# A change to a kernel

A Trainium2 kernel in raw Bass. Each change is traced through the code before it is run; then its result is given, and at the end why.

## The inputs

From the reference program:

~~~python
kernel_name = 'mk_seq_preln_d1_jaxref_r8_34bab7'
~~~

The reference program's inputs, by name, type and shape:

~~~text
L0_attn_x: float32 [2, 2048, 128]
L0_attn_in_W: float32 [128, 128]
L0_attn_in_b: float32 [128]
L0_attn_log_dt: float32 [128]
L0_attn_C: float32 [128, 32, 2]
L0_attn_log_A_real: float32 [128, 32]
L0_attn_A_imag: float32 [128, 32]
L0_attn_D_skip: float32 [128]
L0_attn_glu_W: float32 [256, 128]
L0_attn_glu_b: float32 [256]
L0_attn_out_W: float32 [128, 128]
L0_attn_out_b: float32 [128]
L0_ffn_router_w: float32 [128, 14]
L0_ffn_rms_w: float32 [14, 128]
L0_ffn_w1: float32 [14, 128, 256]
L0_ffn_w2: float32 [14, 256, 128]
L0_ffn_rms_w_s: float32 [2, 128]
L0_ffn_w1_s: float32 [2, 128, 256]
L0_ffn_w2_s: float32 [2, 256, 128]
~~~

## The kernel

This version passes the check below. Parts that the changes do not touch are left out, as marked.

~~~python
from contextlib import ExitStack
import numpy as np
import concourse.bass as bass
from concourse import mybir
F32 = mybir.dt.float32
U32 = mybir.dt.uint32
ALU = mybir.AluOpType
ACT = mybir.ActivationFunctionType
AX = mybir.AxisListType
P = 128
LN_EPS = 1e-5
RMS_EPS = 1.1920929e-07
PI = float(np.pi)
MAGIC = 12582912.0
LOG2E = float(np.log2(np.e))
LN2_HI = 0.693359375
LN2_LO = float(np.log(2.0) - 0.693359375)
TWO_PI = 6.2831850
FACT = [1.0, 1.0, 2.0, 6.0, 24.0, 120.0, 720.0, 5040.0, 40320.0, 362880.0]
def build_kernel(nc, x, in_w, in_b, log_dt, c_par, log_a, a_imag, d_skip, glu_w, glu_b,
                 out_w, out_b, router_w, rms_w, w1, w2, rms_ws, w1s, w2s, out):
    B, L, D = x.shape
    N = a_imag.shape[1]
    NT = B * L // P
    NC = L // P
    NPAIR = D // 2
    NG, HG = 4, D // 4
    PG = HG // 2
    NX = D // 4
    E, ES, HID = w1.shape[0], w1s.shape[0], w1.shape[2]
    EA, HC = E + ES, HID // P
    TOKENS = B * L
    ROUTES = 2 * TOKENS
    STEP = 6
    NBLK = -(-(ROUTES // P + E - 1) // STEP) * STEP
    UNROLL = 2 * STEP
    LOOPS = (NBLK - STEP) // UNROLL
    LOADS = NBLK - STEP + UNROLL
    RB = TOKENS // P + 1
    NULL = E * RB
    NROW = (NULL + 1) * P
    ROW = D + 2
    NOWHERE = 1 << 20
    CH = NT // 4
    TILES = 4
    RSQRT_SEED = float(0x5F1FFFF9)
    SH_FIRST, SH_FILL, SH_LOOP = 18, 2, 2
    SH_BASE = SH_FIRST + SH_FILL
    WOVEN = 8
    SP_PADS = E - 4
    IN_BANKS, OUT_BANKS = (2, 0, 6), (3, 4, 5)
    HALF = NC // 2
# ... lines 53 to 55 left out
    with ctx:
        def sb(name, shape, dt=F32):
            return ctx.enter_context(nc.sbuf_tensor(name, shape, dt))
        def sem(name):
            return ctx.enter_context(nc.semaphore(name))
        bank = [ctx.enter_context(nc.psum_tensor(f"bank{i}", [P, 512], F32)) for i in range(8)]
# ... lines 62 to 110 left out
        yl = area[:, 0:8192].rearrange("p (k i d) -> p k i d", k=2, i=NT)
        ident = sb("ident", [P, P])
        exch = sb("exch", [P, P])
        srow = sb("srow", [P, 1])
# ... lines 115 to 121 left out
        wnat = v2[:, NPAIR - 4:NPAIR, :]
        wT = sb("wT", [P, 4, P])
        p33 = sb("p33", [P, N + 1])
        z33 = sb("z33", [P, N + 1])
# ... lines 126 to 183 left out
        xs_dram = nc.dram_tensor("xs_dram", [NROW, ROW], F32, kind="Internal")
        y_dram = nc.dram_tensor("y_dram", [ROUTES, D], F32, kind="Internal")
        ab_dram = nc.dram_tensor("ab_dram", [D, 2 * N], F32, kind="Internal")
        kp_dram = nc.dram_tensor("kp_dram", [NG * P, 256], F32, kind="Internal")
# ... lines 188 to 227 left out
        q_ps = sem("q_ps")
# ... lines 229 to 244 left out
        y_dve = sem("y_dve")
        y_ready = sem("y_ready")
        xinit_ready = sem("xinit_ready")
        ew_in = sem("ew_in")
# ... lines 249 to 305 left out
        def in_bank(u_):
            if WOVEN <= u_ < SH_FIRST:
                return IN_BANKS[(u_ - WOVEN) % 3]
            return {WOVEN - 3: 2, WOVEN - 1: 3}.get(u_, 6)
        def out_bank(u_):
            return OUT_BANKS[(u_ - WOVEN) // 4] if u_ >= WOVEN else 5 if u_ >= WOVEN - 3 else 7
        def out_at(u_):
            return P * ((u_ - WOVEN) % 4) if u_ >= WOVEN else P * (u_ - (WOVEN - 3)) if u_ >= WOVEN - 3 else P + P * (u_ % 2)
        x_tok = x.rearrange("b (c p) d -> p (b c) d", p=P)
        y_tok = y_dram.ap().rearrange("(k p i) d -> p k i d", p=P, k=2)
        def table_product(engine, g, r):
            return engine.tensor_tensor(v1[:, g * HG:(g + 1) * HG, r], mag[:, g].rearrange("p (h n) -> p h n", h=HG),
                                        trig[g][:, r].rearrange("p (h n) -> p h n", h=HG), ALU.mult)
        def state_copy(k, r, lo, hi):
            m, e = k // 2, k % 2
            dst = s_bd[64 * e + 32 * r:64 * e + 32 * r + 32, m::2, e, :].rearrange("p x (b c) -> p x b c", b=B)
            src = st[32 * k:32 * k + 32, r].rearrange("p x (b c) -> p x b c", b=B)
            return dst[:, :, :, lo + 1:hi + 1], src[:, :, :, lo:hi]
        def y_tiles(i):
            return y_sb[:, :, 16 * i:16 * i + 16].rearrange("p c (x k) -> p c x k", k=4)
        block = ctx.enter_context(nc.Block())
        @block.sync
        def _(sp):
# ... lines 329 to 332 left out
            def load_x(g):
                sp.dma_start(x_sb[:, 8 * g:8 * g + 8, :], x_tok[:, 8 * g:8 * g + 8, :]).then_inc(x_in[g], 16)
# ... lines 335 to 343 left out
            for b in range(4):
                sp.dma_start(dskip[32 * b:32 * b + 8, :], d_skip.rearrange("(g b r) -> b r g", g=NG, b=4)[b],
                             allow_slow_non_contiguous=True).then_inc(dskip_in, 16)
            for g in range(NG):
                if g == 0:
# ... lines 349 to 376 left out
            def block_places(first, n):
                _, places = nc.values_load_multi_w_load_instructions(
                    btab[0:1, bass.ds(first, n)], engines=[mybir.EngineType.SP], min_val=0, max_val=NULL)
                return places
            def load_rows(first, z0, n=4):
                load_blocks(block_places(first, n), z0)
            def load_blocks(places, z0):
                for z, r in enumerate(places, z0):
                    sp.dma_start(xs[:, z, :], xs_rows[:, bass.ds(r, 1), :]
                                 .rearrange("p b c -> p (b c)")).then_inc(xs_in[z], 16)
# ... lines 387 to 390 left out
            def written(k, least):
                _, counts = nc.values_load_multi_w_load_instructions(
                    ltab[0:1, k], engines=[mybir.EngineType.SP], min_val=32 * (least // UNROLL), max_val=32 * (LOOPS + 1))
                return counts
# ... lines 395 to 428 left out
        def _(pool):
            g_ = nc.gpsimd
            steps = [0]
            def link(ins):
                steps[0] += 1
                ins.then_inc(pool_step, 1)
                pool.wait_ge(pool_step, steps[0])
            link(g_.memset(ident[:], 0.0))
            link(g_.affine_select(out=ident[:], in_=ident[:], compare_op=ALU.not_equal, fill=1.0,
                                  base=0, pattern=[[-1, P]], channel_multiplier=1))
            link(g_.memset(exch[:], 0.0))
            link(g_.affine_select(out=exch[:], in_=exch[:], compare_op=ALU.not_equal, fill=1.0,
                                  base=-(P - 1), pattern=[[1, P]], channel_multiplier=1))
            link(g_.iota(srow[:], pattern=[[0, 1]], base=0, channel_multiplier=1,
                         allow_small_or_imprecise_dtypes=True))
            g_.memset(halfpi[:], PI / 2)
            link(g_.memset(zero[:], 0.0))
# ... lines 446 to 503 left out
            link(g_.affine_select(out=upper, in_=ones, compare_op=ALU.is_gt, fill=0.0,
                                  base=0, pattern=[[1, P]], channel_multiplier=-1))
            g_.iota(iota_e, pattern=[[1, E]], base=0, channel_multiplier=0, allow_small_or_imprecise_dtypes=True)
            g_.iota(region, pattern=[[RB * P, E]], base=0, channel_multiplier=0,
                    allow_small_or_imprecise_dtypes=True).then_inc(iota_ready, 1)
            pool.wait_ge(y_ps, 1)
            pool.wait_ge(b_in, 48)
# ... lines 511 to 518 left out
            pool.wait_ge(t0_ps, NG)
            g_.iota(seen[:, :, 0], pattern=[[RB, E]], base=0, channel_multiplier=0, allow_small_or_imprecise_dtypes=True)
            link(g_.memset(first, 1.0))
            g_.memset(first[:, :, 0:1], 0.0).then_inc(iota_ready, 1)
# ... lines 523 to 536 left out
            def send_block(z):
                pool.indirect_dma_start(out=y_dram.ap(), out_offset=bass.IndirectOffsetOnAxis(ap=ybi[:, z:z + 1].bitcast(U32), axis=0),
                                        in_=yb[:, z, :], in_offset=None, bounds_check=last_row,
                                        oob_is_err=False).then_inc(yb_out[z // 2], 16)
# ... lines 541 to 549 left out
        def _(dve):
            v = nc.vector
            steps = [0]
            def link(ins):
                steps[0] += 1
                ins.then_inc(dve_step, 1)
                dve.wait_ge(dve_step, steps[0])
# ... lines 557 to 586 left out
            def ln_stats(g):
                dve.wait_ge(x_in[g], 16)
                for i in range(8 * g, 8 * g + 8):
                    last = v.bn_stats(stats[:, i, :], x_sb[:, i, :])
                link(last)
# ... lines 592 to 627 left out
            def evict_u(i):
                dve.wait_ge(u_ps, i + 1)
                for c in range(4):
                    last = v.scalar_tensor_tensor(out=u[:, :, 4 * i + c], in0=bank[(i + 2) % 8][:, P * c:P * c + P],
                                                  scalar=rstdr[:, 4 * i + c:4 * i + c + 1], in1=inb_bc[:],
                                                  op0=ALU.mult, op1=ALU.add)
                last.then_inc(u_ready, 1)
            def products(g):
                dve.wait_ge(mag_ready, g + 1)
                dve.wait_ge(trig_ready, g + 1)
                table_product(v, g, 0).then_inc(v1_dve, 1)
                table_product(v, g, 1).then_inc(v1_dve, 1)
# ... lines 640 to 667 left out
            def weigh_states(g):
                dve.wait_ge(b_ps, g + 1)
                x_ = slice(8 * g, 8 * g + 8)
                shape = [P, 2, 8, NT]
                own = bank[g][:].rearrange("p (r x c) -> p r x c", r=2, x=8)
                cross = rnd[:, 512 * (g % 2):512 * (g % 2) + 512].rearrange("p (r x c) -> p r x c", r=2, x=8)
                v.tensor_tensor(st[:, :, x_], lw[:, 1:3, x_].unsqueeze(3).broadcast_to(shape), own, ALU.mult)
                link(v.tensor_tensor(cross, lw[:, 5, x_].unsqueeze(1).unsqueeze(3).broadcast_to(shape), own[:, ::-1], ALU.mult))
                v.tensor_tensor(st[:, :, x_], st[:, :, x_], cross, ALU.add).then_inc(st_dve, 1)
# ... lines 677 to 705 left out
            def glu(c):
                dve.wait_ge(ga_ready, c + 1)
                dve.wait_ge(sg_ready, c + 1)
                if c >= 2:
                    dve.wait_ge(o_ps, c - 1)
                v.scalar_tensor_tensor(out=aT[:, c % 2], in0=sg[:, c % 2], scalar=1.0, in1=ga[:, c % 2],
                                       op0=ALU.add, op1=ALU.mult).then_inc(aT_ready, 1)
            def over_experts(a):
                return a.unsqueeze(2).broadcast_to([P, TILES, E])
            after, nb, cnb, wgt = [x_[:] for x_ in e14]
            def gate_shared(u_):
                dve.wait_ge(tanh_ready, u_ + 1)
                z = half[u_ % 3].rearrange("p e m -> p (e m)")
                v.scalar_tensor_tensor(out=z, in0=z, scalar=1.0, in1=bank[in_bank(u_)][:],
                                       op0=ALU.add, op1=ALU.mult).then_inc(gated, 1)
            def add_group(u_, n):
                dve.wait_ge(so_ps, u_ + n)
                v.tensor_tensor(x_sb[:, u_:u_ + n], bank[out_bank(u_)][:, out_at(u_):out_at(u_) + P * n]
                                .rearrange("p (i d) -> p i d", i=n), x_sb[:, u_:u_ + n], ALU.add).then_inc(so_added, n)
# ... lines 725 to 833 left out
            def add_looped(u_):
                dve.wait_ge(so_ps, u_ + 1)
                row = x_sb[:, bass.ds(u_, 1), :].rearrange("p i d -> p (i d)")
                v.tensor_tensor(row, bank[7][:, P:P + D], row, ALU.add).then_inc(so_added, 1)
# ... lines 838 to 881 left out
            v.engine_nop().then_inc(yb_ready, 2)
            def fetch_weights(at, z):
                r = dve.value_load(etab[0:1, bass.ds(at, 1)], min_val=0, max_val=(E - 1) * HID)
                v.tensor_copy(wc[:, z % STEP], v1_flat.rearrange("p (w m) -> p w m", w=2)[:, :, bass.ds(r, HID)]).then_inc(wc_ready, 1)
            dve.wait_ge(w1_ready, CH)
# ... lines 887 to 897 left out
            def finish_pair(q, p):
                row = z = 2 * p % UNROLL
                dve.wait_ge(yb_ps, q + 4)
                v.tensor_copy(ybi[:, z:z + 2].bitcast(U32), xs[:, row:row + 2, D].bitcast(U32))
                v.tensor_tensor(yb[:, z:z + 2], bank[4 + p % 2][:, 0:2 * D].rearrange("p (j d) -> p j d", j=2),
                                xs[:, row:row + 2, D + 1:D + 2].broadcast_to([P, 2, D]), ALU.mult).then_inc(yb_ready, 2)
                for j in range(2):
                    fetch_weights(q * 2 + (STEP + j), z + j)
            def finish_again(q, p, sent):
                dve.wait_ge(yb_out[p], sent)
                finish_pair(q, p)
# ... lines 909 to 936 left out
        def _(act):
            a = nc.scalar
            steps = [0]
            def link(ins):
                steps[0] += 1
                ins.then_inc(act_step, 1)
                act.wait_ge(act_step, steps[0])
# ... lines 944 to 947 left out
            act.dma_start(outb_bc[:], out_b.partition_broadcast(P)).then_inc(b_in, 16)
            act.dma_start(glub[:], glu_b.rearrange("(c p) -> p c", p=P), allow_slow_non_contiguous=True).then_inc(b_in, 16)
            act.dma_start(rmsn[0:E, :], rms_w).then_inc(rms_in, 16)
            act.dma_start(rmsn[E:EA, :], rms_ws).then_inc(rms_in, 16)
            act.dma_start(rw[:], router_w).then_inc(rms_in, 16)
            def evict_xnT(i):
                act.wait_ge(xnT_ps, i + 1)
                if i >= 2:
                    act.wait_ge(u_ps, i - 1)
                a.copy(xnT[:, i % 2, :], bank[i % 2][:]).then_inc(xnT_ready, 1)
            act.wait_ge(const_ready, 1)
            act.wait_ge(wT_ps, 1)
            a.copy(wT[:, 0:3].rearrange("p c m -> p (c m)"), bank[4][:, 0:3 * P])
            a.activation(wT[:, 3], bank[4][:, 3 * P:4 * P], ACT.Copy, scale=0.5).then_inc(wT_ready, 1)
            def magnitude(g):
                act.wait_ge(abb_in[g], 16)
                a.activation(mag[:, g].rearrange("p (h n) -> p h n", h=HG), abb[g][:, :, 0:N], ACT.Exp,
                             scale=srow[:, 0:1]).then_inc(mag_ready, 1)
            def sines(g):
                act.wait_ge(arg_ready, g + 1)
                a.activation(trig[g][:, 1], trig[g][:, 1], ACT.Sin, scale=TWO_PI)
                a.activation(trig[g][:, 0], trig[g][:, 0], ACT.Sin, scale=-TWO_PI,
                             bias=halfpi[:]).then_inc(trig_ready, 1)
            for i in range(2):
                evict_xnT(i)
            act.wait_ge(ab_ready, 1)
            a.activation(mag128[:], ab[:, 0, :], ACT.Exp, scale=float(P))
            act.wait_ge(turns_ready, 1)
            a.activation(sn[:], fr[:], ACT.Sin, scale=TWO_PI)
            a.activation(cs128[:], frq[:, 1, :], ACT.Sin, scale=-TWO_PI, bias=halfpi[:])
            a.activation(sh[:], fr[:, 0, :], ACT.Sin, scale=TWO_PI / 2).then_inc(psin_ready, 1)
            for i in range(2, 5):
                evict_xnT(i)
            magnitude(0)
            evict_xnT(5)
            magnitude(1)
            evict_xnT(6)
            evict_xnT(7)
            act.wait_ge(rev_ps, 1)
            a.copy(rstdr[:], bank[1][:, 0:NT]).then_inc(rev_ready, 1)
            magnitude(2)
            magnitude(3)
            def evict_v2(g):
                for i in range(4 * g, 4 * g + 4):
                    act.wait_ge(v2_ps, i + 1)
                    a.copy(v2[:, 4 * i:4 * i + 4, :], bank[4 + i % 3][:]
                           .rearrange("p (q s) -> p q s", q=4)).then_inc(v2_act, 1)
            def evict_k(g):
                act.wait_ge(k_ps, g + 1)
                link(a.copy(ksb[:, g, 127:255], bank[7][:, 0:P]))
                a.activation(ksb[:, g, 127:128], bank[7][:, 0:1], ACT.Identity,
                             bias=dskip[:, g:g + 1]).then_inc(k_ready, 1)
                act.wait_ge(k_ready, g + 1)
                act.dma_start(kp_dram.ap()[g * P:(g + 1) * P, :], ksb[:, g, :]).then_inc(kp_out[g], 16)
            def add_norm(lo, hi):
                for i in range(lo, hi):
                    last = a.activation(x_sb[:, i, :], x_sb[:, i, :], ACT.Identity, bias=nmr[:, i:i + 1],
                                        scale=rs1p[:, i:i + 1])
                return last
            sines(0)
            sines(1)
            act.wait_ge(q_ps, 1)
            turned = bank[2][:, 0:P].rearrange("p (y q x) -> p y q x", y=2, q=2)
            a.copy(lw[:, 0:2, :], turned[:, :, 0])
            a.copy(lw[:, 3:6:2, :], turned[:, :, 1]).then_inc(lw_act, 1)
            a.copy(rmsT[:], bank[2][:, P:P + EA]).then_inc(rms_ready, 1)
            evict_v2(0)
            act.wait_ge(dskip_in, 64)
            act.wait_ge(ksb_zero, 1)
            evict_k(0)
            sines(2)
            evict_v2(1)
            sines(3)
            evict_k(1)
            act.wait_ge(scaled, 1)
            evict_v2(2)
            add_norm(0, 2)
            evict_k(2)
            evict_v2(3)
            add_norm(2, 4)
            evict_k(3)
            add_norm(4, 16)
            def copy_states(ks, lo, hi):
                for k in ks:
                    for r in range(2):
                        dst, src = state_copy(k, r, lo, hi)
                        last = a.copy(dst, src)
                return last
            act.wait_ge(sbd_zero, 1)
            add_norm(16, 23)
            act.wait_ge(mul_ready, 1)
            copy_states(range(4), 0, HALF)
            add_norm(23, 25).then_inc(x0_ready, 1)
            act.wait_ge(mul_ready, 2)
            copy_states((0, 2), HALF, NC - 1).then_inc(sbd_act, 1)
            a.activation(spare[:], zero[:], ACT.Gelu)
            act.wait_ge(t0_ps, NG)
            def gelu(i):
                act.wait_ge(y_ps, i + 1)
                a.activation(yq[:, 512 * i:512 * i + 512], bank[i][:], ACT.Gelu).then_inc(yq_ready, 1)
            gelu(0)
            for i in range(0, 8, 2):
                gelu(i + 1)
                if i + 2 < 8:
                    gelu(i + 2)
                act.wait_ge(yq_ps, i + 1)
                a.copy(y_tiles(i), bank[i][:].rearrange("p (x k c) -> p c x k", x=4, k=4)).then_inc(y_ready, 1)
            a.activation(spare[:], zero[:], ACT.Exp)
            def copy_yT(c):
                act.wait_ge(yT_ps, c + 1)
                if c >= 2:
                    act.wait_ge(ag_ps, c - 1)
                a.copy(yT[:, c % 2], bank[0][:]).then_inc(yT_ready, 1)
            def gate_glu(c):
                act.wait_ge(ag_ps, c + 1)
                if c >= 2:
                    act.wait_ge(aT_ready, c - 1)
                a.activation(ga[:, c % 2], bank[2][:], ACT.Identity, bias=glub[:, 0:1]).then_inc(ga_ready, 1)
                a.activation(sg[:, c % 2], bank[3][:], ACT.Tanh, bias=glubh[:], scale=0.5).then_inc(sg_ready, 1)
            def normalise(c):
                act.wait_ge(scale_ready, c + 1)
                k = slice(4 * c, 4 * c + 4)
                for i in range(4):
                    last = a.activation(hx[:, 4 * c + i, 0, 0:D], x_sb[:, 4 * c + i, :], ACT.Identity,
                                        bias=shift[:, c, i:i + 1], scale=roots[:, c, 0, i:i + 1])
                last.then_inc(h0_ready, 1)
                act.wait_ge(h0_ready, c + 1)
                a.copy(hx[:, k, 1, 0:D], hx[:, k, 0, 0:D]).then_inc(hx_ready, 1)
            def copy_h0T(c):
                act.wait_ge(hT_ps, c + 1)
                a.copy(h0T[:, 512 * c:512 * c + 512], bank[0][:]).then_inc(hT_ready, 1)
            def copy_x2T(c):
                act.wait_ge(x2T_ps, c + 1)
                if c >= 2:
                    act.wait_ge(r_ps, c - 1)
                a.copy(x2T[:, c % 2], bank[5][:]).then_inc(x2T_ready, 1)
            def tanh_shared(u_):
                act.wait_ge(sh_ps, u_ + 1)
                if u_ >= 3:
                    act.wait_ge(so_ps, u_ - 2)
                a.activation(half[u_ % 3].rearrange("p e m -> p (e m)"), bank[in_bank(u_)][:], ACT.Tanh,
                             scale=0.5).then_inc(tanh_ready, 1)
            def exp_logits(c):
                act.wait_ge(lg_ready, c + 1)
                if c:
                    act.wait_ge(pos_ready, c)
                a.activation(e2[:], less[:], ACT.Exp)
                a.activation(gt, lgm, ACT.Exp).then_inc(ex_ready, 1)
            copy_yT(0)
            link(a.activation(glubh[:], glub[:, 1:2], ACT.Copy, scale=0.5))
            gate_glu(0)
            copy_yT(1)
            gate_glu(1)
            copy_yT(2)
            for i in range(CH + 1):
                if i >= 1:
                    exp_logits(i - 1)
                if i < CH:
                    copy_x2T(i)
                if i >= 1:
                    copy_h0T(i - 1)
                if i == CH - 1:
                    tanh_shared(WOVEN - 3)
                if i < CH:
                    if i == 0:
                        act.wait_ge(ew_in, 32)
                    if i == 1:
                        act.wait_ge(ew2_in, 16 * 2 * HC)
                        a.activation(w2h, w2_sb[:, E:EA].rearrange("p e c d -> p (e c) d"), ACT.Copy,
                                     scale=0.5).then_inc(w2h_ready, 1)
                    for e in (E, E + 1) if i == 0 else (2 * i - 2, 2 * i - 1):
                        last = a.activation(w1_sb[:, e, :], w1_sb[:, e, :], ACT.Copy, scale=rmsT[:, e:e + 1])
                    last.then_inc(w1_ready, 1)
                    normalise(i)
                if i >= 2:
                    tanh_shared(i - 2 if i < CH - 1 else i - 1)
                if i + 3 < CH:
                    copy_yT(i + 3)
                if i + 2 < CH:
                    gate_glu(i + 2)
            def silu_shared(u_, z):
                act.wait_ge(sh_ps, u_ + 1)
                a.activation(ysh[:, z % 2].rearrange("p e m -> p (e m)"), bank[6][:], ACT.Silu).then_inc(sh_ready, 1)
            a.activation(spare[:], zero[:], ACT.Silu)
            act.wait_ge(gated, WOVEN)
            a.nop().then_inc(sh_ready, WOVEN)
            for u_ in range(WOVEN, SH_FIRST):
                act.wait_ge(sh_ps, u_ + 1)
                act.wait_ge(so_ps, u_ - 2)
                a.activation(half[u_ % 3].rearrange("p e m -> p (e m)"), bank[in_bank(u_)][:], ACT.Silu).then_inc(sh_ready, 1)
                e = SP_PADS + u_ - WOVEN
                if e < E:
                    if e == SP_PADS:
                        act.wait_ge(ptab_ready, 1)
                    r = act.value_load(ptab[0:1, e:e + 1], min_val=0, max_val=(NULL - 1) * P)
                    act.dma_start(xs_dram.ap()[bass.ds(r, P), :], xinit[:]).then_inc(pads_out, 16)
            a.nop().then_inc(xt_ready, 2)
            a.nop().then_inc(act_ready, 2)
            def copy_xsT(q, p):
                act.wait_ge(xt_ps, q + 1)
                act.wait_ge(hid_ps, q + 1)
                a.copy(xsT[:, p % 3], bank[p % 2][:, 0:2 * P]).then_inc(xt_ready, 1)
            def silu(q, p):
                act.wait_ge(hid_ps, q + 4)
                act.wait_ge(yb_ps, q + 1)
                a.activation(act_sb[:, p % 3], bank[2 + p % 2][:], ACT.Silu).then_inc(act_ready, 1)
            copy_xsT(0, 0)
            silu(0, 0)
            copy_xsT(1, 1)
            for p in range(STEP // 2):
                silu(p + 1, p + 1)
                copy_xsT(p + 2, p + 2)
                if p < SH_FILL:
                    act.wait_ge(so_ps, SH_FIRST + p - 1)
                    silu_shared(SH_FIRST + p, p)
            with act.Fori(0, LOOPS) as it:
                for p in range(UNROLL // 2):
                    copy_xsT(it * (UNROLL // 2) + (STEP // 2 + p + 2), STEP // 2 + p + 2)
                    silu(it * (UNROLL // 2) + (STEP // 2 + p + 1), STEP // 2 + p + 1)
                    if p % 3 == 0:
                        act.wait_ge(so_ps, it * SH_LOOP + (SH_BASE + p // 3 - 1))
                        silu_shared(it * SH_LOOP + (SH_BASE + p // 3), p // 3)
        @block.tensor
        def _(pe):
            mm, tr = nc.tensor.matmul, nc.tensor.transpose
            pe.wait_ge(const_ready, 1)
            pe.wait_ge(w_in, 48)
            pe.wait_ge(centred, 1)
            for c in range(4):
                last = tr(bank[4][:, P * c:P * c + P], wnat[:, c, :], ident[:])
            last.then_inc(wT_ps, 1)
            def turn_x(i):
                if i % 2 == 0:
                    pe.wait_ge(x_in[i // 2], 16)
                if i >= 2:
                    pe.wait_ge(xnT_ready, i - 1)
                for c in range(4):
                    last = mm(bank[i % 2][:, P * c:P * c + P], x_sb[:, 4 * i + c, :], exch[:], start=True, stop=True)
                last.then_inc(xnT_ps, 1)
            def project_in(i):
                pe.wait_ge(xnT_ready, i + 1)
                if i == 0:
                    pe.wait_ge(wT_ready, 1)
                if i == 7:
                    pe.wait_ge(rev_ready, 1)
                for c in range(4):
                    last = mm(bank[(i + 2) % 8][:, P * c:P * c + P], xnT[:, i % 2, P * c:P * c + P], wT[:, 0, :],
                              start=True, stop=True)
                last.then_inc(u_ps, 1)
            def states(g):
                pe.wait_ge(v1_dve, 2 * g + 2)
                pe.wait_ge(u_ready, 8)
                if g == 2:
                    pe.wait_ge(rms_ready, 1)
                if g == 3:
                    pe.wait_ge(cbig_ready, 1)
                for x_ in range(8):
                    for r in range(2):
                        for k in range(4):
                            h = HG * g + 4 * x_ + k
                            last = mm(bank[g][32 * k:32 * k + 32, 256 * r + 32 * x_:256 * r + 32 * x_ + 32],
                                      v1[:, h, r, :], u[:, h, :], start=True, stop=True)
                last.then_inc(b_ps, 1)
            def turn_tables(g):
                pe.wait_ge(v1_dve, 2 * g + 2)
                for i in range(4 * g, 4 * g + 4):
                    if i >= 3:
                        pe.wait_ge(v2_act, i - 2)
                    for q in range(4):
                        p = 4 * i + q
                        last = tr(bank[4 + i % 3][:, P * q:P * q + P], v1[:, 2 * p:2 * p + 2].rearrange("p h r n -> p (h r n)"), ident[:])
                    last.then_inc(v2_ps, 1)
            def impulse(g):
                if g == 0:
                    pe.wait_ge(cbig_ready, 1)
                else:
                    pe.wait_ge(k_ready, g)
                pe.wait_ge(v2_act, 4 * g + 4)
                for i in range(4):
                    for b in range(4):
                        p = PG * g + 4 * b + i
                        last = mm(bank[7][32 * b:32 * b + 8, 0:P], cbig[:, p, :], v2[:, p, :],
                                  start=(i == 0), stop=(i == 3), skip_group_check=True)
                last.then_inc(k_ps, 1)
            turn_x(0)
            for i in range(8):
                if i < 7:
                    turn_x(i + 1)
                if i == 7:
                    pe.wait_ge(xnT_ready, 8)
                    pe.wait_ge(scaled, 1)
                    mm(bank[1][:, 0:NT], exch[:], rstd[:], start=True, stop=True).then_inc(rev_ps, 1)
                project_in(i)
            pe.wait_ge(u_ready, 2)
            pe.wait_ge(q_ready, 1)
            for c in range(4):
                for k in range(4):
                    mm(bank[2][32 * k:32 * k + 32, 32 * c:32 * c + 32], q1[:, c, :], ident[:, k:P:4], start=True, stop=True)
            pe.wait_ge(rms_in, 48)
            tr(bank[2][:, P:P + EA], rmsn, ident[0:EA, 0:EA])
            tr(bank[3][0:64, 0:P], q2[:].rearrange("p q n -> p (q n)"), ident[:]).then_inc(q_ps, 1)
            pe.wait_ge(u_ready, 5)
            turn_tables(0)
            states(0)
            impulse(0)
            for g in range(1, NG):
                states(g)
                turn_tables(g)
                impulse(g)
            pe.wait_ge(k_ready, NG)
            pe.wait_ge(v2_act, 16)
            pe.wait_ge(st_dve, NG)
            for g in range(NG):
                pe.wait_ge(hank_in[g], 64)
                for q in range(HG):
                    h = HG * g + q
                    k, x_ = h % 4, h // 4
                    last = mm(bank[x_ // 4][32 * k:32 * k + 32, P * (x_ % 4):P * (x_ % 4) + P], u[:, h, :], hank[g][:, q, :],
                              start=(x_ % 4 == 0), stop=False, skip_group_check=True)
                last.then_inc(t0_ps, 1)
            pe.wait_ge(sbd_act, 1)
            pe.wait_ge(sbd_dve, 1)
            def read_states(i):
                for p in range(8 * i, 8 * i + 8):
                    m, x_ = p % 2, p // 2
                    last = mm(bank[i][64 * m:64 * m + 64, P * (x_ % 4):P * (x_ % 4) + P],
                              s_bd[:, p].rearrange("p e c -> p (e c)"), v2[:, p, :],
                              start=False, stop=(x_ % 4 == 3), skip_group_check=True)
                last.then_inc(y_ps, 1)
            def turn_gelu(i):
                pe.wait_ge(yq_ready, i + 1)
                for q in range(4):
                    last = tr(bank[i][:, P * q:P * q + P], yq[:, 512 * i + P * q:512 * i + P * q + P], ident[:])
                last.then_inc(yq_ps, 1)
            for i in range(10):
                if i < 8:
                    read_states(i)
                if i >= 2:
                    turn_gelu(i - 2)
            pe.wait_ge(y_ready, 4)
            pe.wait_ge(y_dve, 4)
            pe.wait_ge(iota_ready, 1)
            mm(bank[1][:, 0:E], ones, rw[:], start=True, stop=True).then_inc(rwm_ps, 1)
            def turn_y(c):
                if c:
                    pe.wait_ge(yT_ready, c)
                if c >= 4:
                    pe.wait_ge(hT_ready, c - 3)
                for q in range(4):
                    last = tr(bank[0][:, P * q:P * q + P], y_sb[:, 4 * c + q, :], ident[:])
                last.then_inc(yT_ps, 1)
            def glu_products(c):
                pe.wait_ge(yT_ready, c + 1)
                if c:
                    pe.wait_ge(ga_ready, c)
                    pe.wait_ge(sg_ready, c)
                mm(bank[2][:], wT[:, 1, :], yT[:, c % 2], start=True, stop=True)
                mm(bank[3][:], wT[:, 2, :], yT[:, c % 2], start=True, stop=True).then_inc(ag_ps, 1)
            def project_out(c):
                pe.wait_ge(aT_ready, c + 1)
                if c:
                    pe.wait_ge(x2_ready, c)
                for q in range(4):
                    last = mm(bank[4][:, P * q:P * q + P], aT[:, c % 2, P * q:P * q + P], wT[:, 3, :], start=True, stop=True)
                last.then_inc(o_ps, 1)
            def turn_h0(c):
                pe.wait_ge(h0_ready, c + 1)
                pe.wait_ge(yT_ready, min(c + 4, CH))
                if c:
                    pe.wait_ge(hT_ready, c)
                for q in range(4):
                    last = tr(bank[0][:, P * q:P * q + P], hx[:, 4 * c + q, 0, 0:D], ident[:])
                last.then_inc(hT_ps, 1)
            def turn_x2(c):
                pe.wait_ge(x2_ready, c + 1)
                if c:
                    pe.wait_ge(x2T_ready, c)
                for q in range(4):
                    last = tr(bank[5][:, P * q:P * q + P], x_sb[:, 4 * c + q, :], ident[:])
                last.then_inc(x2T_ps, 1)
            def route(c):
                pe.wait_ge(x2T_ready, c + 1)
                pe.wait_ge(rwc_ready, 1)
                if c:
                    pe.wait_ge(lg_ready, c)
                for i in range(TILES):
                    last = mm(bank[1][:, E * i:E * i + E], x2T[:, c % 2, P * i:P * i + P], rw[:], start=True, stop=True)
                last.then_inc(r_ps, 1)
            def count_routes(c):
                pe.wait_ge(m_ready, c + 1)
                if c:
                    pe.wait_ge(pos_ready, c)
                here = bank[7][:, 0:TILES * E]
                mm(here, upper, seen[:, :, 1:TILES + 1].rearrange("p e i -> p i e"), start=True, stop=False)
                mm(here, ones, upto[:, :, 0:TILES].rearrange("p e i -> p i e"), start=False, stop=True).then_inc(rank_ps, 1)
            def shared_in(u_):
                if u_ < WOVEN - 3:
                    pe.wait_ge(gated, u_)
                elif u_ == WOVEN - 3:
                    pe.wait_ge(ga_ready, CH)
                elif u_ == WOVEN - 2:
                    pe.wait_ge(gated, WOVEN - 3)
                elif u_ == WOVEN - 1:
                    pe.wait_ge(sg_ready, CH)
                elif u_ == WOVEN:
                    pe.wait_ge(gated, WOVEN - 2)
                elif u_ == WOVEN + 1:
                    pe.wait_ge(hT_ready, CH)
                elif u_ == WOVEN + 2:
                    pe.wait_ge(gated, WOVEN - 1)
                else:
                    pe.wait_ge(sh_ready, u_ - 2)
                for e in range(ES * HC):
                    last = mm(bank[in_bank(u_)][:, P * e:P * e + P], w1_sb[:, E + e // HC, P * (e % HC):P * (e % HC) + P],
                              h0T[:, P * u_:P * u_ + P], start=True, stop=True)
                last.then_inc(sh_ps, 1)
            def shared_out(u_):
                if u_ < WOVEN:
                    pe.wait_ge(gated, u_ + 1)
                    if u_ == WOVEN - 3:
                        pe.wait_ge(x2T_ready, CH)
                    elif 2 <= u_ < WOVEN - 3:
                        pe.wait_ge(so_added, u_ - 1)
                else:
                    pe.wait_ge(sh_ready, u_ + 1)
                if u_ == WOVEN:
                    pe.wait_ge(gated, WOVEN)
                elif u_ == WOVEN + 4:
                    pe.wait_ge(x2_ready, CH)
                elif u_ == WOVEN + 8:
                    pe.wait_ge(so_added, WOVEN)
                for e in range(ES * HC):
                    last = mm(bank[out_bank(u_)][:, out_at(u_):out_at(u_) + D], half[u_ % 3][:, e, :],
                              w2h[:, e, :] if u_ < WOVEN else w2_sb[:, E + e // HC, e % HC, :],
                              start=(e == 0), stop=(e == ES * HC - 1))
                last.then_inc(so_ps, 1)
            turn_y(0)
            glu_products(0)
            turn_y(1)
            project_out(0)
            glu_products(1)
            turn_y(2)
            for i in range(CH + 1):
                if i < CH:
                    turn_x2(i)
                if i == CH - 1:
                    shared_in(WOVEN - 3)
                if i == CH:
                    shared_in(WOVEN - 1)
                if i >= 1:
                    turn_h0(i - 1)
                if 3 <= i < CH:
                    shared_out(i - 3)
                if i >= 1:
                    count_routes(i - 1)
                if i == CH:
                    mm(bank[1][:, 0:E], ones, upto[:, :, TILES], start=True, stop=True).then_inc(count_ps, 1)
                    shared_out(WOVEN - 3)
                    shared_out(WOVEN - 2)
                if i + 1 < CH:
                    project_out(i + 1)
                if i < CH:
                    route(i)
                if i + 2 < CH:
                    glu_products(i + 2)
                if i == 2:
                    pe.wait_ge(w1_ready, 1)
                    pe.wait_ge(w2h_ready, 1)
                if 2 <= i < CH:
                    shared_in(i - 2 if i < CH - 1 else WOVEN - 2)
                if i + 3 < CH:
                    turn_y(i + 3)
            shared_in(WOVEN)
            shared_in(WOVEN + 1)
            shared_out(WOVEN - 1)
            shared_in(WOVEN + 2)
            shared_out(WOVEN)
            shared_in(WOVEN + 3)
            pe.wait_ge(cols_ready, 1)
            mm(bank[1][0:1, P:2 * P], cols[:, 0:1], ident[:], start=True, stop=True)
            mm(bank[1][0:1, 2 * P:3 * P], cols[:, 1:2], ident[:], start=True, stop=True).then_inc(rows_ps, 1)
            pe.wait_ge(pos_ready, CH)
            for u_ in range(WOVEN + 1, SH_FIRST):
                shared_out(u_)
                if u_ + 3 < SH_FIRST:
                    shared_in(u_ + 3)
            pe.wait_ge(sh_ready, SH_FIRST)
            pe.wait_ge(x2_ready, CH)
            def shared_in_loop(u_):
                pe.wait_ge(sh_ready, u_)
                for e in range(ES * HC):
                    last = mm(bank[6][:, P * e:P * e + P], w1_sb[:, E + e // HC, P * (e % HC):P * (e % HC) + P],
                              h0T[:, bass.ds(u_ * P, P)], start=True, stop=True)
                last.then_inc(sh_ps, 1)
            def shared_out_loop(u_, z):
                pe.wait_ge(sh_ready, u_ + 1)
                for e in range(ES * HC):
                    last = mm(bank[7][:, P:P + D], ysh[:, z % 2, e, :],
                              w2_sb[:, E + e // HC, e % HC, :], start=(e == 0), stop=(e == ES * HC - 1))
                last.then_inc(so_ps, 1)
            pe.nop().then_inc(hid_ps, 3)
            pe.nop().then_inc(yb_ps, 3)
            def turn_rows(q, loads, p):
                for j in range(2):
                    pe.wait_ge(xs_in[(2 * p + j) % UNROLL], loads)
                pe.wait_ge(xt_ready, q + 1)
                for j in range(2):
                    last = tr(bank[p % 2][:, P * j:P * j + P], xs[:, (2 * p + j) % UNROLL, 0:D], ident[:])
                last.then_inc(xt_ps, 1)
            def first_matrix(q, p):
                pe.wait_ge(xt_ready, q + 3)
                pe.wait_ge(wc_ready, q * 2 + 2)
                pe.wait_ge(act_ready, q + 1)
                for j in range(2):
                    for c in range(HC):
                        last = mm(bank[2 + p % 2][:, HID * j + P * c:HID * j + P * c + P],
                                  wc[:, (2 * p + j) % STEP, 1, P * c:P * c + P], xsT[:, p % 3, P * j:P * j + P],
                                  start=True, stop=True)
                last.then_inc(hid_ps, 1)
            def second_matrix(q, p, kept=None):
                pe.wait_ge(act_ready, q + 3)
                if kept is not None:
                    pe.wait_ge(yb_ready, kept)
                for j in range(2):
                    for c in range(HC):
                        last = mm(bank[4 + p % 2][:, D * j:D * j + D], act_sb[:, p % 3, HID * j + P * c:HID * j + P * c + P],
                                  wc[:, (2 * p + j) % STEP, 0, P * c:P * c + P], start=(c == 0), stop=(c == HC - 1))
                last.then_inc(yb_ps, 1)
            turn_rows(0, 16, 0)
            pe.wait_ge(so_added, SH_FIRST)
            first_matrix(0, 0)
            turn_rows(1, 16, 1)
            for p in range(STEP // 2):
                second_matrix(p, p, 2 * p if p else None)
                first_matrix(p + 1, p + 1)
                turn_rows(p + 2, 16, p + 2)
                if p >= 1:
                    if p >= 2:
                        pe.wait_ge(so_added, SH_FIRST + p - 1)
                    shared_out_loop(SH_FIRST + p - 1, p - 1)
                if p < SH_FILL:
                    shared_in_loop(SH_FIRST + p)
            with pe.Fori(0, LOOPS) as it:
                for p in range(UNROLL // 2):
                    g = STEP // 2 + p
                    turn_rows(it * (UNROLL // 2) + (g + 2), it * 16 + 16 * (1 + 2 * (g + 2) // UNROLL), g + 2)
                    first_matrix(it * (UNROLL // 2) + (g + 1), g + 1)
                    second_matrix(it * (UNROLL // 2) + g, g, it * UNROLL + 2 * g)
                    if p % 3 == 0:
                        shared_in_loop(it * SH_LOOP + (SH_BASE + p // 3))
                    if p % 3 == 1:
                        pe.wait_ge(so_added, it * SH_LOOP + (SH_BASE + p // 3))
                        shared_out_loop(it * SH_LOOP + (SH_BASE + p // 3), p // 3)
            pe.wait_ge(xt_ready, NBLK // 2 + 4)
            pe.wait_ge(act_ready, NBLK // 2 + 3)
            pe.wait_ge(so_added, SH_BASE)
            for c in range(CH // 2):
                rows = slice(4 * c, 4 * c + 4)
                if c % 2 == 0:
                    pe.wait_ge(low_in[c // 2], 16)
                mm(bank[c][:], ident[:], x_sb[:, rows].rearrange("p i d -> p (i d)"), start=True, stop=False)
                mm(bank[c][:], ident[:], yl[:, 0, rows].rearrange("p i d -> p (i d)"), start=False, stop=True).then_inc(sum_ps, 1)
_INS = ['L0_attn_x', 'L0_attn_in_W', 'L0_attn_in_b', 'L0_attn_log_dt', 'L0_attn_C', 'L0_attn_log_A_real',
        'L0_attn_A_imag', 'L0_attn_D_skip', 'L0_attn_glu_W', 'L0_attn_glu_b', 'L0_attn_out_W', 'L0_attn_out_b',
        'L0_ffn_router_w', 'L0_ffn_rms_w', 'L0_ffn_w1', 'L0_ffn_w2', 'L0_ffn_rms_w_s', 'L0_ffn_w1_s', 'L0_ffn_w2_s']
def kernel(**inputs):
    import concourse.bacc as bacc
    from concourse.bass_utils import run_bass_kernel_spmd
    nc = bacc.Bacc("TRN2", target_bir_lowering=False, num_devices=1)
    arrays, args = {}, []
    for name in _INS:
        a = np.ascontiguousarray(inputs[name])
        arrays[f"in_{name}"] = a
        args.append(nc.dram_tensor(f"in_{name}", a.shape, mybir.dt.from_np(a.dtype), kind="ExternalInput").ap())
    out = nc.dram_tensor("out_x", (2, 2048, 128), F32, kind="ExternalOutput").ap()
    build_kernel(nc, *args, out)
    r = run_bass_kernel_spmd(nc, [arrays], core_ids=[0])
    return r.results[0]["out_x"]
~~~

## The check

Each version is built for the chip and then run in the instruction-level simulator with its race detector on. The run must end, and the outputs must be finite and agree with the reference within bounds. A version can fail by a data race, a semaphore race, a deadlock, NaN or inf, wrong values, a read of memory that it has not written, or a refusal by the build. The simulator fills memory that was never written with NaN and refuses most reads of bytes that still belong to an earlier tile. The race detector takes semaphore waits and drains, with what follows from them, as order. Queue order serves between TensorE's matmuls and transposes, except in the row-tile case below; on another engine it does not order a compute instruction's write after an earlier compute instruction's read, whatever the distance. It also counts as data races, when nothing orders them, two engines on one PSUM bank and 32-partition quadrant, reads included; two matmuls from different row tiles of one tiling mode into one bank and quadrant; and two Pool instructions in which different Q7 cores both read or both write the same 16 partitions, the cores being counted from each operand's start partition. A wait on an engine's compute instruction covers its earlier compute instructions. Most reads of SBUF or PSUM bytes last written under another tensor's name are refused, padding included.

## Change 1, to the kernel above

~~~diff
--- before.py
+++ after.py
@@ -1170,6 +1170,9 @@
         @block.tensor
         def _(pe):
             mm, tr = nc.tensor.matmul, nc.tensor.transpose
+            def keep_busy(at, n):
+                for _ in range(n):
+                    mm(at, ident[:], wT[:, 0:2], start=True, stop=True)
             pe.wait_ge(const_ready, 1)
             pe.wait_ge(w_in, 48)
             pe.wait_ge(centred, 1)
@@ -1246,6 +1249,7 @@
             pe.wait_ge(rms_in, 48)
             tr(bank[2][:, P:P + EA], rmsn, ident[0:EA, 0:EA])
             tr(bank[3][0:64, 0:P], q2[:].rearrange("p q n -> p (q n)"), ident[:]).then_inc(q_ps, 1)
+            keep_busy(bank[3][:, 256:512], 2)
             pe.wait_ge(u_ready, 5)
             turn_tables(0)
             states(0)
@@ -1258,6 +1262,8 @@
             pe.wait_ge(v2_act, 16)
             pe.wait_ge(st_dve, NG)
             for g in range(NG):
+                if g >= 2:
+                    keep_busy(bank[7][:, 256:512], 4)
                 pe.wait_ge(hank_in[g], 64)
                 for q in range(HG):
                     h = HG * g + q
@@ -1284,6 +1290,8 @@
                     read_states(i)
                 if i >= 2:
                     turn_gelu(i - 2)
+            pe.wait_ge(y_ready, 3)
+            keep_busy(bank[4][:, 0:256], 1)
             pe.wait_ge(y_ready, 4)
             pe.wait_ge(y_dve, 4)
             pe.wait_ge(iota_ready, 1)
@@ -1382,8 +1390,10 @@
                               start=(e == 0), stop=(e == ES * HC - 1))
                 last.then_inc(so_ps, 1)
             turn_y(0)
+            keep_busy(bank[4][:, 0:256], 1)
             glu_products(0)
             turn_y(1)
+            keep_busy(bank[4][:, 0:256], 3)
             project_out(0)
             glu_products(1)
             turn_y(2)
~~~

### Trace

1. The hunks, in order.
 - A helper `keep_busy(at, n)` issues n matmuls of `ident` by `wT[:, 0:2]` into `at`, each with start and stop, no increment and no wait.
 - Site a: two into `bank[3][:, 256:512]`, after the transpose that increments `q_ps`.
 - Site b: four into `bank[7][:, 256:512]` before the Hankel groups g=2 and g=3.
 - Site c: a wait `y_ready >= 3`, then one into `bank[4][:, 0:256]`.
 - Sites d and e: one after `turn_y(0)` and three after `turn_y(1)`, into the same columns of bank 4.

2. Are the operands legal? `ident` is [128,128]; `wT[:, 0:2]` is [128, 2, 128], 256 moving columns; each output is [128, 256] fp32, 1 KiB inside one bank. `count_routes` already pairs a flat output with a 3-D moving operand. The printed writes of `wT` are ACT's two before `wT_ready`, and `project_in(0)` waits `wT_ready >= 1` before every new site. The reads are of written, ordered data.

3. Site a, earlier users of bank 3. `project_in(1)` writes bank (1+2)%8 = 3, and `evict_u(1)` reads it on DVE. `pe.wait_ge(u_ready, 2)` covers that read. No later projection uses bank 3: i=2..7 go to banks 4, 5, 6, 7, 0, 1.

4. Site a, later users. `tr(bank[3][0:64, 0:P], q2...)` fills partitions 0-63 and increments `q_ps`, so its result is then free to be read. The new matmuls follow at once, on all 128 partitions of bank 3, with `pe.wait_ge(u_ready, 5)` only after them. Which engine reads the transposed q2? ACT's whole block is printed: after `q_ps` it reads only `bank[2]`. Pool and DMA cannot reach PSUM. That leaves DVE, in lines left out.

5. Could that DVE read be ordered against the new matmuls? To precede them, PE would have to wait on something DVE raises after the read, and there is no wait between the transpose and `keep_busy`. To follow them, DVE would have to wait on a later PE increment. The old code protects bank 3 at `states(3)` with `pe.wait_ge(cbig_ready, 1)`, and `impulse(0)` waits for it too, so the read fits before `cbig_ready`. PE increments between `keep_busy` and that wait are only `v2_ps` 1..4 and `b_ps` 1. `v2_ps` serves ACT's `evict_v2`; `b_ps` serves `weigh_states(0)`. A DVE that built `cbig` only after `b_ps` would be covered, but the signal made for this result is `q_ps`. The exact DVE wait is not printed.

6. Does using different columns help? The read is columns 0-127, the write columns 256-511, of one 2 KiB bank, quadrants 0 and 1. The Trainium skill's PSUM page says that collisions go by bank and 32-partition quadrant, even at disjoint columns. With `q_ps` as DVE's release, the two accesses are unordered.

7. Site b. Bank 7 last held `impulse(3)`; ACT's `evict_k(3)` reads it and `k_ready >= 4` is waited before the loop. Hankel g=2 has x_=16..23, banks 4 and 5; g=3 has x_=24..31, banks 6 and 7. Could the has_written bits set by the filler spoil bank 7's sum? For x_=28, `start=(x_ % 4 == 0)` clears the bank's bits in each quadrant k=0..3; x_=29..31 then overwrite their own columns. Bank 7 gets no filler after that, so `read_states(7)` adds to proper values.

8. Site c. `turn_gelu(4)` wrote bank 4; ACT copies i=0,2,4,6, raising `y_ready` to 1,2,3,4. Value 3 is thus the copy of bank 4, and it covers ACT's earlier gelu read. No DVE `y_dve` turn should involve bank 4, as ACT owns even i. ACT reaches 3 from `yq_ps >= 5`, already issued: no cycle.

9. Sites d and e. Between them PE works in banks 0, 2 and 3. Bank 4's next reader is released by `o_ps` 1, incremented by `project_out(0)`, which comes after all the filler on the same engine and starts afresh with `start=True`. Queue order serves between these TensorE writes, all full-row tiles.

10. Sites b to e close on their waits, and none of the filler feeds a value. Site a stands: filler in bank 3 immediately after the signal that hands bank 3 to DVE. The forecast is a PSUM bank conflict there; the remaining doubt is a hidden DVE wait on a later PE signal.

Verdict before the run: it fails with a data race (chance of passing: 16 in 100).

### Result

The version failed with a data race.

~~~text
PsumBankConflict: PSUM bank conflict (core 0): DVE READ(bank3) and the earlier PE WRITE(bank3) both use PSUM bank 3, partitions 0-31, and nothing orders them: the earlier instruction is PE instruction #89 and engine DVE is only synchronized with PE instructions through #87.
Prior Instruction I-3839 :  PE Matmult out=[dt.float32@bank3_set+256:[[512, 128], [1, 256]]] in=[dt.float32@wT_set:[[512, 128], [1, 256]], dt.float32@ident_set:[[128, 128], [1, 128]]] start_tensor_calc=True stop_tensor_calc=True tile_size=(128, 128) tile_position=(0, 0) 
Current Instruction I-1551 : DVE TensorCopy wait:S[q_ps]>=1 out=[dt.float32@cbig_set:[[512, 64], [32, 16], [10, 4]]] in=[dt.float32@bank3_set:[[512, 64], [2, 64]]] 
~~~

## Trying a fix

Steps 4 to 6 found this: PE #89 is site a's filler in bank 3, while DVE's `q_ps >= 1` covers PE only through #87, the transpose. The filler must precede that increment; there `u_ready >= 2` already frees bank 3, and no new wait is needed.

~~~diff
--- before.py
+++ after.py
@@ -1249,6 +1249,6 @@
             pe.wait_ge(rms_in, 48)
             tr(bank[2][:, P:P + EA], rmsn, ident[0:EA, 0:EA])
+            keep_busy(bank[3][:, 256:512], 2)
             tr(bank[3][0:64, 0:P], q2[:].rearrange("p q n -> p (q n)"), ident[:]).then_inc(q_ps, 1)
-            keep_busy(bank[3][:, 256:512], 2)
             pe.wait_ge(u_ready, 5)
             turn_tables(0)
~~~

Both filler matmuls now come before the transpose that raises `q_ps`, so DVE's wait covers them. `evict_u(1)` has already finished with bank 3, and the transpose writes other columns in queue order. No semaphore count changes. The remaining risk is a fault at sites b to e that the first message hid, chiefly a left-out reader of bank 4 or 7; steps 7 to 9 find none in the printed lines. Chance of passing: 90 in 100.

The patched version passed the check.

The run confirms that the filler placed before the transpose is ordered before DVE's copy; the check is a run in the simulator, not on a chip. The patch cures the fault without a new wait. It gives up the filler between the signal and `pe.wait_ge(u_ready, 5)`: `q_ps` now comes behind two fillers. The sentence in the try that the filler must precede the increment is too strict. By the printed lines, `bank[5]` after that wait would serve as well, since `evict_u(3)` is then covered; that version was not run.

## Why change 1 failed

The deciding rule, from the Trainium skill's PSUM page, is that two engines must be ordered per bank and 32-partition quadrant, whichever columns they touch. Before the change, the next printed PE write in that bank after the transpose was in `states(3)`, behind `pe.wait_ge(cbig_ready, 1)`. A chip would be harmed if the accesses overlap: the same page reports `PSUM_COLLISION` and wrong data for reads, even at disjoint columns.

The trace in hindsight. The forecast before the run of the change was right. Steps 4 and 6 decided it. Two statements in step 4 are false. ACT's block is not printed whole, since lines 944 to 947 are left out; they run before ACT raises `wT_ready`, which PE needs before it can raise `q_ps`, so a wait on `q_ps` in them would deadlock, and ACT is still excluded as the reader. ACT also does not read only `bank[2]` after `q_ps`: `evict_v2` reads banks 4 to 6, and `gelu(3)` and `gate_glu` read bank 3, but behind later PE increments, when bank 3 no longer holds the transposed q2. The message confirms DVE. Step 5 left the DVE wait open, since those lines are left out; the message settles it as `q_ps >= 1`. Step 8 rested partly on left-out DVE lines for the odd `y_dve` copies. The patched version keeps the fillers of sites b to e, so its pass bears out steps 7 to 9 in the simulator.

To carry over. When a filler matmul is added just after an instruction whose increment releases a PSUM bank to another engine, check that bank and its quadrants for the released reader, even where the columns differ. Put the filler before that increment, in another bank, or after a wait on a signal raised after the released read. In each case, every earlier access of another engine to the bank and quadrants that it writes must be ordered before it.
